# Gate logits of the first mixture layer: row sums divided between ScalarE and VectorE, with new buffer roles, semaphore counts and release of the shared scratch

A Trainium2 kernel in raw Bass, reviewed for correctness before it was run.

## The reference

~~~python
import numpy as np
import jax
import jax.numpy as jnp
def _softmax(x, axis=-1):
    return jax.nn.softmax(x, axis=axis)
def _gelu(x):
    return jax.nn.gelu(x, approximate=True)
def _silu(x):
    return jax.nn.silu(x)
def _sigmoid(x):
    return jax.nn.sigmoid(x)
def _layernorm(x, axis=-1, eps=1e-05):
    m = jnp.mean(x, axis=axis, keepdims=True)
    v = jnp.var(x, axis=axis, keepdims=True)
    return (x - m) / jnp.sqrt(v + eps)
def _scatter_add(tgt, idx, src, axis=0):
    return tgt.at[idx].add(src)
def _segment_sum(src, seg, n):
    return jax.ops.segment_sum(src, seg, n)
kernel_name = 'mk_adj_ffn_d2_adj_r2_1c24be'
def setup_inputs(seed: int=0):
    np.random.seed(seed)
    _w = jnp.asarray
    def _rec_inputs():
        import jax
        import jax.numpy as jnp
        _gk = jax.random.key(seed)
        x = -0.0005207 + 1.001 * jax.random.normal(jax.random.fold_in(_gk, 1), (4096, 128), jnp.float32)
        _a = jax.random.bernoulli(jax.random.fold_in(_gk, 2), 0.000488281, (4096, 4096))
        _a = jnp.logical_or(_a, jnp.swapaxes(_a, -1, -2))
        _a = jnp.logical_or(_a, jnp.eye(4096, dtype=bool))
        _af = _a.astype(jnp.float32)
        _af = _af * jax.random.uniform(jax.random.fold_in(_gk, 3), (4096, 4096), jnp.float32, 0.05, 1)
        adj = _af
        return (x, adj)
    x, adj = _rec_inputs()
    def _L0_gnn_setup():
        import jax, jax.numpy as jnp
        import numpy as np
        THRESH = 1e-06
        EPS = 1e-08
        LN_EPS = 1e-05
        def _layer(h, M, W_in, b_in, W_out, b_out, W_self, b_self, gamma, beta):
            A = M / (jnp.sum(M, axis=0, keepdims=True) + EPS)
            mask = A > THRESH
            W = jnp.where(mask, A, 0.0)
            T = h @ W_in + b_in
            weighted_sum = jnp.einsum('ji,jd->id', W, T)
            weight_sum = jnp.sum(W, axis=0)
            has_edge = jnp.any(mask, axis=0)
            agg = jnp.where(has_edge[:, None], weighted_sum / (weight_sum[:, None] + EPS), T)
            agg = agg @ W_out + b_out
            out = agg + (h @ W_self + b_self)
            mu = jnp.mean(out, axis=-1, keepdims=True)
            var = jnp.mean(jnp.square(out - mu), axis=-1, keepdims=True)
            out = (out - mu) * jax.lax.rsqrt(var + LN_EPS) * gamma + beta
            return out
        key = jax.random.key(seed)
        ks = jax.random.split(key, 16)
        N, D_IN, D_H, D_OUT = (4096, 128, 256, 128)
        s = 0.05
        return {'node_features': jax.random.normal(ks[0], (N, D_IN), jnp.float32), 'mobility_matrix': jax.random.uniform(ks[1], (N, N), jnp.float32), 'W_in1': jax.random.normal(ks[2], (D_IN, D_H)) * s, 'b_in1': jnp.zeros((D_H,)), 'W_out1': jax.random.normal(ks[3], (D_H, D_H)) * s, 'b_out1': jnp.zeros((D_H,)), 'W_self1': jax.random.normal(ks[4], (D_IN, D_H)) * s, 'b_self1': jnp.zeros((D_H,)), 'g1': jnp.ones((D_H,)), 'be1': jnp.zeros((D_H,)), 'W_in2': jax.random.normal(ks[5], (D_H, D_OUT)) * s, 'b_in2': jnp.zeros((D_OUT,)), 'W_out2': jax.random.normal(ks[6], (D_OUT, D_OUT)) * s, 'b_out2': jnp.zeros((D_OUT,)), 'W_self2': jax.random.normal(ks[7], (D_H, D_OUT)) * s, 'b_self2': jnp.zeros((D_OUT,)), 'g2': jnp.ones((D_OUT,)), 'be2': jnp.zeros((D_OUT,))}
    _L0_gnn_all = _L0_gnn_setup()
    _L0_gnn_in = {k: v for k, v in _L0_gnn_all.items() if k in ('W_in1', 'b_in1', 'W_out1', 'b_out1', 'W_self1', 'b_self1', 'g1', 'be1', 'W_in2', 'b_in2', 'W_out2', 'b_out2', 'W_self2', 'b_self2', 'g2', 'be2')}
    del _L0_gnn_all
    def _L0_ffn_setup():
        import math
        import jax, jax.numpy as jnp
        import numpy as np
        CAPACITY_FACTOR = 1.25
        key = jax.random.key(seed)
        ks = jax.random.split(key, 5)
        B, L, D, F, E = (8, 4096, 128, 512, 8)
        h = jax.random.normal(ks[0], (B, L, D), dtype=jnp.float32)
        gate_w = jax.random.normal(ks[1], (D, E), dtype=jnp.float32) * 0.02
        gate_b = jnp.zeros((E,), dtype=jnp.float32)
        w1 = jax.random.normal(ks[2], (E, D, F), dtype=jnp.float32) * (1.0 / math.sqrt(D))
        b1 = jnp.zeros((E, F), dtype=jnp.float32)
        w2 = jax.random.normal(ks[3], (E, F, D), dtype=jnp.float32) * (1.0 / math.sqrt(F))
        b2 = jnp.zeros((E, D), dtype=jnp.float32)
        return {'h': h, 'gate_w': gate_w, 'gate_b': gate_b, 'w1': w1, 'b1': b1, 'w2': w2, 'b2': b2}
    _L0_ffn_all = _L0_ffn_setup()
    _L0_ffn_in = {k: v for k, v in _L0_ffn_all.items() if k in ('gate_w', 'gate_b', 'w1', 'b1', 'w2', 'b2')}
    del _L0_ffn_all
    def _L1_gnn_setup():
        import jax, jax.numpy as jnp
        import numpy as np
        N = 5000
        F = 128
        key = jax.random.key(seed)
        k1, k2 = jax.random.split(key)
        x = jax.random.normal(k1, (N, F), dtype=jnp.float32)
        A = jax.random.uniform(k2, (N, N), dtype=jnp.float32)
        W = jnp.ones((F,), dtype=jnp.float32)
        return {'input': x, 'A': A, 'W': W}
    _L1_gnn_all = _L1_gnn_setup()
    _L1_gnn_in = {k: v for k, v in _L1_gnn_all.items() if k in ('W',)}
    del _L1_gnn_all
    def _L1_ffn_setup():
        import jax, jax.numpy as jnp
        import numpy as np
        B, T, IN_DIM = (64, 128, 128)
        HID, OUT_DIM = (256, 128)
        N_LAYERS, N_EXPERTS, N_SHARED = (2, 16, 1)
        key = jax.random.key(seed)
        ks = jax.random.split(key, 10)
        s = 0.02
        x = jax.random.normal(ks[0], (B, T, IN_DIM), dtype=jnp.float32)
        route_id = jax.random.randint(ks[1], (B,), 0, N_EXPERTS)
        Wi = jax.random.normal(ks[2], (HID, IN_DIM), dtype=jnp.float32) * s
        bi = jnp.zeros((HID,), dtype=jnp.float32)
        Wr = jax.random.normal(ks[3], (N_LAYERS, N_EXPERTS, HID, HID), dtype=jnp.float32) * s
        br = jax.random.normal(ks[4], (N_LAYERS, N_EXPERTS, HID), dtype=jnp.float32) * s
        Ws = jax.random.normal(ks[5], (N_LAYERS, N_SHARED, HID, HID), dtype=jnp.float32) * s
        bs = jax.random.normal(ks[6], (N_LAYERS, N_SHARED, HID), dtype=jnp.float32) * s
        Wo = jax.random.normal(ks[7], (OUT_DIM, HID), dtype=jnp.float32) * s
        bo = jnp.zeros((OUT_DIM,), dtype=jnp.float32)
        return {'x': x, 'route_id': route_id, 'Wi': Wi, 'bi': bi, 'Wr': Wr, 'br': br, 'Ws': Ws, 'bs': bs, 'Wo': Wo, 'bo': bo}
    _L1_ffn_all = _L1_ffn_setup()
    _L1_ffn_in = {k: v for k, v in _L1_ffn_all.items() if k in ('route_id', 'Wi', 'bi', 'Wr', 'br', 'Ws', 'bs', 'Wo', 'bo')}
    del _L1_ffn_all
    return {'x': x, 'adj': adj, 'L0_gnn_W_in1': _L0_gnn_in['W_in1'], 'L0_gnn_b_in1': _L0_gnn_in['b_in1'], 'L0_gnn_W_out1': _L0_gnn_in['W_out1'], 'L0_gnn_b_out1': _L0_gnn_in['b_out1'], 'L0_gnn_W_self1': _L0_gnn_in['W_self1'], 'L0_gnn_b_self1': _L0_gnn_in['b_self1'], 'L0_gnn_g1': _L0_gnn_in['g1'], 'L0_gnn_be1': _L0_gnn_in['be1'], 'L0_gnn_W_in2': _L0_gnn_in['W_in2'], 'L0_gnn_b_in2': _L0_gnn_in['b_in2'], 'L0_gnn_W_out2': _L0_gnn_in['W_out2'], 'L0_gnn_b_out2': _L0_gnn_in['b_out2'], 'L0_gnn_W_self2': _L0_gnn_in['W_self2'], 'L0_gnn_b_self2': _L0_gnn_in['b_self2'], 'L0_gnn_g2': _L0_gnn_in['g2'], 'L0_gnn_be2': _L0_gnn_in['be2'], 'L0_ffn_gate_w': _L0_ffn_in['gate_w'], 'L0_ffn_gate_b': _L0_ffn_in['gate_b'], 'L0_ffn_w1': _L0_ffn_in['w1'], 'L0_ffn_b1': _L0_ffn_in['b1'], 'L0_ffn_w2': _L0_ffn_in['w2'], 'L0_ffn_b2': _L0_ffn_in['b2'], 'L1_gnn_W': _L1_gnn_in['W'], 'L1_ffn_route_id': _L1_ffn_in['route_id'], 'L1_ffn_Wi': _L1_ffn_in['Wi'], 'L1_ffn_bi': _L1_ffn_in['bi'], 'L1_ffn_Wr': _L1_ffn_in['Wr'], 'L1_ffn_br': _L1_ffn_in['br'], 'L1_ffn_Ws': _L1_ffn_in['Ws'], 'L1_ffn_bs': _L1_ffn_in['bs'], 'L1_ffn_Wo': _L1_ffn_in['Wo'], 'L1_ffn_bo': _L1_ffn_in['bo']}
def reference(x, adj, L0_gnn_W_in1, L0_gnn_b_in1, L0_gnn_W_out1, L0_gnn_b_out1, L0_gnn_W_self1, L0_gnn_b_self1, L0_gnn_g1, L0_gnn_be1, L0_gnn_W_in2, L0_gnn_b_in2, L0_gnn_W_out2, L0_gnn_b_out2, L0_gnn_W_self2, L0_gnn_b_self2, L0_gnn_g2, L0_gnn_be2, L0_ffn_gate_w, L0_ffn_gate_b, L0_ffn_w1, L0_ffn_b1, L0_ffn_w2, L0_ffn_b2, L1_gnn_W, L1_ffn_route_id, L1_ffn_Wi, L1_ffn_bi, L1_ffn_Wr, L1_ffn_br, L1_ffn_Ws, L1_ffn_bs, L1_ffn_Wo, L1_ffn_bo):
    import jax
    import jax.numpy as jnp
    def _L0_gnn_ref(node_features, mobility_matrix, W_in1, b_in1, W_out1, b_out1, W_self1, b_self1, g1, be1, W_in2, b_in2, W_out2, b_out2, W_self2, b_self2, g2, be2):
        import jax, jax.numpy as jnp
        import numpy as np
        THRESH = 1e-06
        EPS = 1e-08
        LN_EPS = 1e-05
        def _layer(h, M, W_in, b_in, W_out, b_out, W_self, b_self, gamma, beta):
            A = M / (jnp.sum(M, axis=0, keepdims=True) + EPS)
            mask = A > THRESH
            W = jnp.where(mask, A, 0.0)
            T = h @ W_in + b_in
            weighted_sum = jnp.einsum('ji,jd->id', W, T)
            weight_sum = jnp.sum(W, axis=0)
            has_edge = jnp.any(mask, axis=0)
            agg = jnp.where(has_edge[:, None], weighted_sum / (weight_sum[:, None] + EPS), T)
            agg = agg @ W_out + b_out
            out = agg + (h @ W_self + b_self)
            mu = jnp.mean(out, axis=-1, keepdims=True)
            var = jnp.mean(jnp.square(out - mu), axis=-1, keepdims=True)
            out = (out - mu) * jax.lax.rsqrt(var + LN_EPS) * gamma + beta
            return out
        h = _layer(node_features, mobility_matrix, W_in1, b_in1, W_out1, b_out1, W_self1, b_self1, g1, be1)
        h = jax.nn.relu(h)
        h = _layer(h, mobility_matrix, W_in2, b_in2, W_out2, b_out2, W_self2, b_self2, g2, be2)
        h = jax.nn.relu(h)
        return h
    def _L0_ffn_ref(h, gate_w, gate_b, w1, b1, w2, b2):
        import math
        import jax, jax.numpy as jnp
        import numpy as np
        CAPACITY_FACTOR = 1.25
        B, L, D = h.shape
        E = gate_w.shape[1]
        T = B * L
        C = max(1, math.ceil(CAPACITY_FACTOR * T / E))
        x = h.reshape(T, D)
        logits = x @ gate_w + gate_b
        probs = jax.nn.softmax(logits, axis=-1)
        idx = jnp.argmax(probs, axis=-1)
        prb = jnp.take_along_axis(probs, idx[:, None], axis=1)[:, 0]
        one_hot = jax.nn.one_hot(idx, E, dtype=jnp.float32)
        pos = (jnp.cumsum(one_hot, axis=0) * one_hot).sum(-1).astype(jnp.int32) - 1
        kept = pos < C
        pos_safe = jnp.where(kept, pos, C)
        buf = jnp.zeros((E, C, D), dtype=h.dtype).at[idx, pos_safe].set(x, mode='drop')
        hmid = jax.nn.relu(jnp.einsum('ecd,edf->ecf', buf, w1) + b1[:, None, :])
        ybuf = jnp.einsum('ecf,efd->ecd', hmid, w2) + b2[:, None, :]
        pos_g = jnp.minimum(pos, C - 1)
        y_tok = ybuf[idx, pos_g] * (prb * kept)[:, None]
        y = y_tok.reshape(B, L, D)
        y = jnp.nan_to_num(y, nan=0.0, posinf=10000.0, neginf=-10000.0)
        return y
    def _L1_gnn_ref(input, A, W):
        import jax, jax.numpy as jnp
        import numpy as np
        N = 5000
        F = 128
        hidden = input * W
        return A @ hidden
    def _L1_ffn_ref(x, route_id, Wi, bi, Wr, br, Ws, bs, Wo, bo):
        import jax, jax.numpy as jnp
        import numpy as np
        B, T, IN_DIM = (64, 128, 128)
        HID, OUT_DIM = (256, 128)
        N_LAYERS, N_EXPERTS, N_SHARED = (2, 16, 1)
        flat = x.reshape(-1, x.shape[-1])
        n_tok = flat.shape[0]
        route = jnp.repeat(route_id, n_tok // route_id.shape[0])
        h = jax.nn.relu(flat @ Wi.T + bi)
        n_layers, n_experts = (Wr.shape[0], Wr.shape[1])
        for l in range(n_layers):
            shared = (jnp.einsum('nd,shd->snh', h, Ws[l]) + bs[l][:, None, :]).mean(axis=0)
            routed = jnp.zeros_like(h)
            for e in range(n_experts):
                ye = h @ Wr[l, e].T + br[l, e]
                routed = routed + jnp.where((route == e)[:, None], ye, 0.0)
            h = jax.nn.relu(shared + routed + h)
        out = h @ Wo.T + bo
        return out.reshape(*x.shape[:-1], out.shape[-1])
    x = x + _L0_gnn_ref(_layernorm(x, axis=-1), adj, L0_gnn_W_in1, L0_gnn_b_in1, L0_gnn_W_out1, L0_gnn_b_out1, L0_gnn_W_self1, L0_gnn_b_self1, L0_gnn_g1, L0_gnn_be1, L0_gnn_W_in2, L0_gnn_b_in2, L0_gnn_W_out2, L0_gnn_b_out2, L0_gnn_W_self2, L0_gnn_b_self2, L0_gnn_g2, L0_gnn_be2)
    x = x + _L0_ffn_ref(_layernorm(x, axis=-1)[None], L0_ffn_gate_w, L0_ffn_gate_b, L0_ffn_w1, L0_ffn_b1, L0_ffn_w2, L0_ffn_b2)[0]
    x = x + _L1_gnn_ref(_layernorm(x, axis=-1), adj, L1_gnn_W)
    x = x + _L1_ffn_ref(_layernorm(x, axis=-1)[None], L1_ffn_route_id, L1_ffn_Wi, L1_ffn_bi, L1_ffn_Wr, L1_ffn_br, L1_ffn_Ws, L1_ffn_bs, L1_ffn_Wo, L1_ffn_bo)[0]
    return x
_drawn_inputs = setup_inputs
def setup_inputs(seed=0):
    import zlib
    import numpy as np
    out = dict(_drawn_inputs(seed))
    spreads = {'L0_gnn_b_in1': (0.0, 0.1),
     'L0_gnn_b_out1': (0.0, 0.1),
     'L0_gnn_b_self1': (0.0, 0.1),
     'L0_gnn_g1': (1.0, 0.2),
     'L0_gnn_be1': (0.0, 0.1),
     'L0_gnn_b_in2': (0.0, 0.1),
     'L0_gnn_b_out2': (0.0, 0.1),
     'L0_gnn_b_self2': (0.0, 0.1),
     'L0_gnn_g2': (1.0, 0.2),
     'L0_gnn_be2': (0.0, 0.1),
     'L0_ffn_gate_b': (0.0, 0.1),
     'L0_ffn_b1': (0.0, 0.8),
     'L0_ffn_b2': (0.0, 0.711),
     'L1_gnn_W': (1.0, 0.2),
     'L1_ffn_bi': (0.0, 0.8),
     'L1_ffn_bo': (0.0, 0.1)}
    factors = {'L1_ffn_Wi': 3.341,
     'L1_ffn_Wr': 7.205,
     'L1_ffn_br': 8.0,
     'L1_ffn_Ws': 7.185,
     'L1_ffn_bs': 8.0}
    for name, (base, spread) in spreads.items():
        noise = np.random.default_rng([zlib.crc32(name.encode()), seed]).standard_normal(out[name].shape)
        drawn = base * np.exp(spread * noise) if base else spread * noise
        out[name] = jnp.asarray(drawn.astype(out[name].dtype))
    for name, factor in factors.items():
        out[name] = (out[name] * factor).astype(out[name].dtype)
    return out
~~~

## The kernel before

This version passed the check below.

Parts that the change does not touch are left out, as marked.

~~~python
from contextlib import ExitStack
import concourse.bass as bass
from concourse import mybir
F32 = mybir.dt.float32
BF16 = mybir.dt.bfloat16
I8 = mybir.dt.int8
I32 = mybir.dt.int32
U32 = mybir.dt.uint32
ALU = mybir.AluOpType
ACT = mybir.ActivationFunctionType
AX = mybir.AxisListType
ds = bass.ds
P = 128
N = 4096
D = 128
DH = 256
NT = N // P
BT = 4
BW = BT * P
NB = N // BW
HT = NT // 2
HALF = HT * BW
QT = NT // 4
QUART = QT * BW
E1 = 8
F1 = 512
FK = F1 // P
CAP = -(-5 * N // (4 * E1))
CT = CAP // P
EPARTS = ((0, 3), (3, CT))
LPARTS = ((0, 2), (2, 4), (4, CT))
CHUNKS = ((0, 1), (1, 3), (3, 6), (6, 10), (10, 14), (14, 18), (18, 24), (24, 32))
FIRST = 1
XPARTS = tuple((t, t + BT) for t in range(0, NT, BT))
XC = len(XPARTS)
LAST = D - 1
WARM = 12
ROW = D + 2
E2 = 16
SEG = N // 64
SB = BW // SEG
KH = DH // P
L2 = 2
SH = SB // 2
NG = L2 * SB // SH
# ... lines 46 to 48 left out
THRESH = 1e-6
EPS = 1e-8
LN_EPS = 1e-5
GELU_SCALE = -4096.0
SUM_MAX = 4.0 / 4096.0 / THRESH
EMPTY_SCALE = -1024.0
INF = float("inf")
BIG = 1.0e4
NOWHERE = 1.0e6
CW = 2048
NC = HALF // CW
def build(nc, A, out):
    ctx = ExitStack()
    with ctx:
        def sb(name, shape, dt=F32):
            return ctx.enter_context(nc.sbuf_tensor(name, shape, dt))
        def pb(name, shape, dt=F32):
            return ctx.enter_context(nc.psum_tensor(name, shape, dt))
        def sem(name):
            return ctx.enter_context(nc.semaphore(name))
        thr_d = nc.dram_tensor("thr_d", [NB, BW], F32).ap()
        disp_d = nc.dram_tensor("disp_d", [E1 * CAP, ROW], F32).ap()
        y_d = nc.dram_tensor("y_d", [N, D], F32).ap()
        w_d = nc.dram_tensor("w_d", [L2 * E2, P, KH * DH], F32).ap()
        ring = [[sb(f"ring{s}{h}", [P, HALF]) for h in range(2)] for s in range(2)]
        S = sb("S", [P, NT * D])
        U = sb("U", [P, NT * D])
        R = sb("R", [P, NT * D])
# ... lines 77 to 80 left out
        W = sb("W", [P, 2 * DH + KH * 2 * D])
# ... lines 82 to 103 left out
        WORK = 24 * 256 + 88
# ... lines 105 to 107 left out
        pA, thr, aT = [part(BW * i, BW) for i in range(3)]
        hT = [part(BW * i, BW) for i in (3, 4)]
        own = part(5 * BW, BW)
        z1 = part(6 * BW, BT * DH)
        h1T = part(8 * BW, KH * BW)
        junk = part(10 * BW, CW // 4).bitcast(I8)
        turned_sums = part(11 * BW, BW)
        p2T, xb, o2, hnT, msk = [part(BW * i, BW) for i in range(5)]
        thr2 = [part(BW * (5 + i), BW) for i in range(2)]
        rows = part(7 * BW, BT * ROW)
        at = 7 * BW + BT * ROW
        g2, be2 = part(at, D), part(at + D, D)
        at += 2 * D
        lg, ex, sc, cw, w8, ends, gbc, shift = [part(at + 32 * i, 32) for i in range(8)]
        at += 256
        lmax, esum, slot_f, tok, over, limit = [part(at + 4 * i, 4) for i in range(6)]
        at += 24
        off, placed, gsum = [part(at + E1 * i, E1) for i in range(3)]
        at += 3 * E1
        idx = part(at, BT).bitcast(U32)
        at += 4
        oh = part(at, 16).bitcast(BF16)
        at += 16
        rb4 = part(at, 4)
        at += 4
        gate_rows = part(at, E1 * D)
        at += E1 * D
        gate_part = [part(at, BW), hnT, msk]
        assert at + BW <= WORK
        BY_ROWS = range(1, NB)
        HALVES = 2 * BT
        at = 0
        e_rows = [part(at + CT * ROW * i, CT * ROW) for i in range(2)]
        at += 2 * CT * ROW
        early = 7 * BW - (F1 + FK * D + D + FK)
        assert early >= at + F1 + FK * D and early >= 4 * BW
        e_w1 = [part(early, F1), part(at, F1)]
        e_w2 = [part(early + F1, FK * D), part(at + F1, FK * D)]
        at = 7 * BW
        e_b2 = [part(early + F1 + FK * D, D), part(at, D)]
        e_b1 = [part(early + F1 + FK * D + D, FK), part(at + D, FK)]
        at += D + FK
        e_idx = [part(at + 8 * i, CT).bitcast(U32) for i in range(2)]
        at += 16
        e_xT = U[:, 0:CAP]
        e_hm = U[:, CAP:(1 + FK) * CAP]
        e_y = [R[:, CAP * i:CAP * (i + 1)] for i in range(2)]
        e_lim, e_sub = [R[:, CAP * (2 + i):CAP * (3 + i)] for i in range(2)]
        e_odd = R[:, CAP * 4:CAP * 5].bitcast(I32)
        e_tags = [R[:, CAP * 5 + 2 * CT * i:CAP * 5 + 2 * CT * (i + 1)].rearrange("p (t c) -> p t c", t=CT, c=2) for i in range(2)]
        w_i = part(at, DH)
        at += DH
        w_o = part(at, KH * D)
        at += KH * D
        b_o = part(at, D)
        at += D
        b_i = part(at, KH)
        b_r = part(at + KH, L2 * KH * E2)
        at += KH + L2 * KH * E2
        b_s = part(at, L2 * KH)
        w_g = part(at + L2 * KH, 1)
# ... lines 169 to 181 left out
        SLICE = 4
        NS = L2 * E2 // SLICE
# ... lines 184 to 186 left out
        STORED = ((), (), (0,), (1,), (2, 3), (4,), (5, 6), (7,))
        HC = D // 2
        NQ = NT // 2
        QP = NQ // 4
        SW = BW // 2
# ... lines 192 to 210 left out
        SPLIT = range(1, NB)
# ... lines 212 to 216 left out
        HW = BW // 2
# ... lines 218 to 226 left out
        rstd3, nm3, ve3 = [e_rows[0][:, NT * i:NT * (i + 1)] for i in range(2, 5)]
        def tiles(ap, n=BT, w=D):
            return ap.rearrange("p (t d) -> p t d", t=n, d=w)
        sel = R[:, BW:BW + 1]
# ... lines 231 to 246 left out
        WEIGHTS = ((R[:, t_at:t_at + 1664 + KH], "first_weights"), (t_b1, "first_biases"), (b_us[:, D:2 * D], "b_out2_bc"),
                   (W_us[:, :, D:2 * D], "W_self2"), (gb1[:, :], "gb1"), (wgate[:, :], "gate_w"))
        zeros = U[:, 10 * ROW:10 * ROW + BW]
        FREE = -(-(10 * ROW + BW) // BW)
        NZ = N * D // (P * BW)
        FILLED = 16 * (NZ + 4)
# ... lines 253 to 255 left out
        PA = [pb(f"PA{i}", [P, BW]) for i in range(2)]
        SR = pb("SR", [P, BW])
        SM = pb("SM", [P, BW])
        T = [pb(f"T{i}", [P, BW]) for i in range(2)]
        O = [pb(f"O{i}", [P, BW]) for i in range(2)]
        HB = [PA[0], PA[1], SR, SM]
        LB = [SR, SM, O[0], O[1]]
        YB = [O[0], O[1], T[0]]
# ... lines 264 to 318 left out
        s_gate_rows = sem("s_gate_rows")
        s_gate_part = sem("s_gate_part")
        s_gate_sum = sem("s_gate_sum")
        s_gsum = sem("s_gsum")
        s_l2 = sem("s_l2")
        s_ex = sem("s_ex")
        s_oh = sem("s_oh")
# ... lines 326 to 339 left out
        s_wts3 = sem("s_wts3")
        s_yin = [sem(f"s_yin{c}") for c in range(len(CHUNKS))]
        s_mv3 = sem("s_mv3")
        s_rstd3 = sem("s_rstd3")
# ... lines 344 to 403 left out
        def store_half(eng, h):
            n = BT // 2
            at = (NB - 1) * BT + h * n
            eng.dma_start(out_t[:, at:at + n, :], tiles(ob[:, h * n * D:(h + 1) * n * D], n)).then_inc(s_last[h], 16)
        block = ctx.enter_context(nc.Block())
        @block.sync
        def _(sp):
# ... lines 411 to 450 left out
            def block_inputs(j, slot):
                sp.wait_ge(s_clean2, j - 1)
                alone(sp)
                sp.dma_start(thr2[slot][:, :], thr_d[ds(j, 1), :].to_broadcast([P, BW])).then_inc(s_thr2[slot], 16)
            def load_xb(j):
                sp.wait_ge(s_x1, j + 1)
                alone(sp)
                sp.dma_start(tiles(xb), x_t[:, ds(j * BT, BT), :]).then_inc(s_xb, 16)
            def tail_inputs():
                sp.wait_ge(s_u2u, 2 * NB)
# ... lines 461 to 463 left out
                sp.dma_start(gbc, A["gate_b_bc"]).then_inc(s_wts2, 16)
                sp.dma_start(gate_rows, A["gate_rows"]).then_inc(s_gate_rows, 16)
                sp.dma_start(w_s, A["WsT"]).then_inc(s_wself, 16)
            def refill2(j, slot):
                for n, q in enumerate(ORDER2):
                    if n < 3:
                        sp.wait_ge(s_quart2, (j - 2) * 3 + n + 1)
                    else:
                        sp.wait_ge(s_agg2, j - 1)
                    alone(sp)
                    load_quarter(sp, adjc, j, slot, q)
                    if n == 1:
                        if j == 2:
                            tail_inputs()
                        load_xb(j - 2)
                block_inputs(j, slot)
            for j in range(2, NB):
                refill2(j, 1 - j % 2)
            load_xb(NB - 2)
            for n, q in enumerate(ORDER2):
                if n < 3:
                    sp.wait_ge(s_quart2, (NB - 2) * 3 + n + 1)
                else:
                    sp.wait_ge(s_agg2, NB - 1)
                load_quarter(sp, adjT, 0, 1, q)
            load_xb(NB - 1)
            def load_weights(e, par):
                sp.dma_start(e_w1[par], A["w1"][ds(e, 1)].rearrange("o p f -> (o p) f")).then_inc(s_ein[par], 16)
                sp.dma_start(e_w2[par], A["w2"][ds(e, 1)].rearrange("o p f -> (o p) f")).then_inc(s_ein[par], 16)
                sp.dma_start(e_b1[par], A["b1"][ds(e, 1)].rearrange("o p f -> (o p) f")).then_inc(s_ein[par], 16)
                sp.dma_start(e_b2[par], A["b2_bc"][ds(e, 1)].rearrange("o p f -> (o p) f")).then_inc(s_ein[par], 16)
            sp.wait_ge(s_clean2, NB)
            alone(sp)
            for n, q in enumerate(ORDER2):
                if n == 2:
                    sp.wait_ge(s_gate_sum, (NB - 1) * HALVES)
                    alone(sp)
                    load_weights(0, 0)
                if n < 3:
                    sp.wait_ge(s_quart2, (NB - 1) * 3 + n + 1)
                else:
                    sp.wait_ge(s_agg2, NB)
                at = q % 2 * QUART
                sp.dma_start(ring[0][q // 2][:, at:at + QUART], A["Wr"][q // 2, :, at:at + QUART]).then_inc(s_ring[0][q], 16)
            sp.wait_ge(s_sc, 16 * NT)
            def load_rows(e, par):
                sp.dma_start(tiles(e_rows[par], CT, ROW), disp_t[:, ds(e * CT, CT), :]).then_inc(s_rin[par], 16)
            load_rows(0, 0)
            load_rows(1, 1)
            load_weights(1, 1)
            for dst, name in F2_INPUTS:
                sp.dma_start(dst, A[name]).then_inc(s_wts3, 16)
            for e in range(2, E1):
                sp.wait_ge(s_xTp, e - 1)
                sp.wait_ge(s_tags, e - 1)
                alone(sp)
                load_rows(e, e % 2)
                sp.wait_ge(s_ye, e)
                alone(sp)
                load_weights(e, e % 2)
                for i in STORED[e]:
                    sp.wait_ge(s_pre, i + 1)
                    alone(sp)
                    sp.dma_start(w_d[SLICE * i:SLICE * (i + 1)].rearrange("e p n -> p e n"), slice_of(i)).then_inc(s_wkept, 16)
            for par in range(2):
                sp.wait_ge(s_sc2[par], 16 * CT * E1 // 2)
            for c, (lo, hi) in enumerate(CHUNKS):
                sp.dma_start(tiles(R[:, lo * D:hi * D], hi - lo), y_t[:, lo:hi, :]).then_inc(s_yin[c], 16)
            def load_group(k, g):
                if k > 1:
# ... lines 534 to 539 left out
            def refill3(b, q):
# ... lines 541 to 547 left out
                load_quarter(sp, adjT, b, 1, q)
            sp.wait_ge(s_wts3, 16 * len(F2_INPUTS))
            sp.wait_ge(s_wkept, 16 * NS)
            refill3(1, 0)
# ... lines 552 to 576 left out
        def _(act):
            def check(k, q):
                slot = slot_of(k)
                if q == 0 and k >= 2:
                    act.wait_ge(s_bad, k - 1)
                    alone(act)
# ... lines 583 to 601 left out
                last.then_inc(s_z, 1)
            def relu_h1(k):
                if k == 0:
                    act.wait_ge(s_wts, 16 * len(WEIGHTS))
                act.wait_ge(s_zT, k + 1)
                for f in range(KH):
                    last = nc.scalar.activation(h1T[:, f * BW:(f + 1) * BW], T[f][:, :], ACT.Relu,
                                                bias=gb1[:, KH + f:KH + f + 1], scale=gb1[:, f:f + 1])
                last.then_inc(s_h1T, 1)
            act.wait_ge(s_const, 1)
            for q in range(4):
                check(0, q)
            evac_hT(0)
            for k in range(1, NB):
                evac_hT(k)
                check(k, 0)
                check(k, 1)
                normalise(k - 1)
                relu_h1(k - 1)
                check(k, 2)
                check(k, 3)
            normalise(NB - 1)
            relu_h1(NB - 1)
            def step2(k, slot, rnd, prev, nxt):
                if not prev:
                    return
                act.wait_ge(s_agg2, k)
                act.wait_ge(s_t2, k)
                nc.scalar.copy(p2T, PA[1 - slot][:, :]).then_inc(s_p2, 1)
                if k in BY_ROWS:
                    for n in range(HALVES):
                        act.wait_ge(s_gate_part, (k - 1) * HALVES + n + 1)
                        alone(act)
                        part_of = gate_part[n % len(gate_part)]
                        for i in range(E1 // 2):
                            some = part_of[:, i * D:(i + 1) * D]
                            at = n * (E1 // 2) + i
                            last = nc.scalar.activation(some, some, ACT.Copy, accum_out=lg[:, at:at + 1])
                        last.then_inc(s_gate_sum, 1)
                else:
                    act.wait_ge(s_hn2p, 1)
                    nc.scalar.copy(hnT, T[1][:, :]).then_inc(s_hn2T, 1)
                if k == NB:
                    act.wait_ge(s_shift, 1)
                    for t in range(BT):
                        at = (NB - 1) * BW + t * D
                        last = nc.scalar.activation(rows[:, t * ROW:t * ROW + D], S[:, at:at + D], ACT.Identity,
                                                    bias=placed[:, BT + t:BT + t + 1], scale=rstd[:, t:t + 1])
                    last.then_inc(s_rows, 1)
                act.wait_ge(s_l2, k)
                nc.scalar.activation(ex, lg, ACT.Exp).then_inc(s_ex, 1)
            peeled(act, step2, lambda k: step2(k, 0, 0, True, False))
            def expert(e, par):
                act.wait_ge(s_xTp, e + 1)
                nc.scalar.copy(e_xT[:, 0:BW], T[0][:, :])
                nc.scalar.copy(e_xT[:, BW:CAP], T[1][:, 0:CAP - BW]).then_inc(s_xT, 1)
                act.wait_ge(s_ein[par], (e // 2 + 1) * 64)
                if e == E1 - 1:
                    for n, (lo, hi) in enumerate(LPARTS):
                        for f in range(FK):
                            q = n * FK + f
                            act.wait_ge(s_h1, e * (2 * FK) + q + 1)
                            nc.scalar.activation(e_hm[:, f * CAP + lo * P:f * CAP + hi * P], HB[q % 4][:, 0:(hi - lo) * P],
                                                 ACT.Relu, bias=e_b1[par][:, f:f + 1]).then_inc(s_hm, 1)
                    return
                for q in range(2 * FK):
                    f, c = q // 2, q % 2
# ... lines 669 to 671 left out
            for e in range(E1):
                expert(e, e % 2)
            act.wait_ge(s_wts3, 16 * len(F2_INPUTS))
            act.wait_ge(s_fin2, 1)
            for c, (lo, hi) in enumerate(CHUNKS):
# ... lines 677 to 702 left out
            def step3(k, slot, rnd, prev, nxt):
# ... lines 704 to 720 left out
                for n in range(L2 * SB):
                    l, s = n // SB, n % SB
                    dst = (h_b, h_a)[l]
                    if n == SB and k in SPLIT:
                        act.wait_ge(s_cross, k)
                        nc.scalar.copy(Eh, PA[0][:, 0:SW])
# ... lines 727 to 747 left out
        def _(pool):
# ... lines 749 to 758 left out
            def inv_sqrt(n, var, s_in, at_in, s_out, nth, ve=ve, rstd=rstd):
# ... lines 760 to 763 left out
                alone(pool)
                nc.gpsimd.tensor_tensor(rstd[:, 0:n], ve[:, 0:n], neg_half[:, 0:1].to_broadcast([P, n]), ALU.pow).then_inc(s_out, 1)
            mv8 = tiles(mv[:, :], 8, 2)
            nc.gpsimd.memset(at_last, 0.0)
            for c, (lo, hi) in enumerate(XPARTS):
                inv_sqrt(hi - lo, tiles(mv0, NT, 2)[:, lo:hi, 1], s_mv0, c + 1, s_rstd0, c + 1, ve0[:, lo:hi], rstd0[:, lo:hi])
            nc.gpsimd.memset(at_last[:, LAST:D], 1.0)
            nc.gpsimd.affine_select(out=sel, in_=sel, compare_op=ALU.not_equal, fill=1.0, base=-LAST,
# ... lines 772 to 780 left out
            pool.drain()
            nc.gpsimd.memset(tiles(fill, 10, ROW)[:, :, D + 1], NOWHERE).then_inc(s_zero, 1)
            def moments(k):
                pool.wait_ge(s_mv, k + 1)
# ... lines 785 to 787 left out
                alone(pool)
                nc.gpsimd.tensor_tensor(rstd[:, 0:BT], ve[:, 0:BT], neg_half[:, 0:1].to_broadcast([P, BT]), ALU.pow)
                pool.drain()
                nc.gpsimd.tensor_tensor(nm, nm, rstd[:, 0:BT], ALU.mult).then_inc(s_rstd, 1)
            def own_T2(k):
                pool.wait_ge(s_u2u, 2 * k + 2)
                alone(pool)
                at = cols_of(k)
                nc.gpsimd.tensor_tensor(tiles(own), tiles(U[:, at]), ne[:, blk(k) * BT:(blk(k) + 1) * BT].unsqueeze(2).to_broadcast([P, BT, D]), ALU.mult)
                pool.drain()
                nc.gpsimd.tensor_tensor(R[:, at], R[:, at], own, ALU.add).then_inc(s_own, 1)
# ... lines 799 to 808 left out
            def step2(k, slot, rnd, prev, nxt):
                if not prev:
                    return
                for nth in (2 * k - 1, 2 * k):
                    pool.wait_ge(s_mv2, nth)
                    alone(pool)
                    nc.gpsimd.tensor_tensor(rstd[:, 0:BT], ve[:, 0:BT], neg_half[:, 0:1].to_broadcast([P, BT]), ALU.pow).then_inc(s_rstd2, 1)
                pool.wait_ge(s_idx, k)
                if k == NB:
# ... lines 818 to 833 left out
            for c, (lo, hi) in enumerate(CHUNKS):
                pool.wait_ge(s_mv3, c + 1)
                alone(pool)
                power = nc.gpsimd.tensor_tensor(rstd3[:, lo:hi], ve3[:, lo:hi], neg_half[:, 0:1].to_broadcast([P, hi - lo]), ALU.pow)
                if c < FIRST:
                    power.then_inc(s_rstd3, 1)
# ... lines 840 to 844 left out
            def store_rows(k):
                pool.wait_ge(s_out, k + 1)
                alone(pool)
                nc.gpsimd.dma_start(out_t[:, ds((k - 1) * BT, BT), :], tiles(ob)).then_inc(s_stored, 16)
            def add_bias(k, normed):
                pool.wait_ge(s_hn3, normed)
                alone(pool)
                nc.gpsimd.tensor_tensor(tiles(x3_of(k)), tiles(x3_of(k)), b_o.unsqueeze(1).to_broadcast([P, BT, D]), ALU.add).then_inc(s_x3b, 1)
            first_power = 8 + XC
            for k in range(1, NB):
# ... lines 855 to 858 left out
            for h in range(2):
                some = slice(h * H2, (h + 1) * H2)
                inv_sqrt(H2, mv8[:, some, 1], s_mv4, NB + h, s_rstd4, first_power + NB + h, ve[:, some], rstd[:, some])
            store_rows(NB - 1)
            add_bias(NB, NB + 1)
        @block.vector
        def _(dve):
            mv8 = tiles(mv[:, :], 8, 2)
            def stats(tile_of, n, first=0):
                for t in range(first, n):
# ... lines 869 to 910 left out
            def verdict(k):
# ... lines 912 to 914 left out
                alone(dve)
                nc.vector.tensor_reduce(cdiff, csum[slot_of(k)], AX.X, ALU.add)
                dve.drain()
                nc.vector.tensor_reduce(smax, sumc, AX.X, ALU.max)
                nc.vector.tensor_scalar(bad1, cdiff, 0.0, None, ALU.not_equal)
                dve.drain()
                nc.vector.scalar_tensor_tensor(bad, smax, SUM_MAX, bad1, ALU.is_ge, ALU.add).then_inc(s_bad, 1)
                nc.vector.tensor_tensor(tiles(empties), identb.unsqueeze(1).to_broadcast([P, BT, P]), nn.unsqueeze(2).to_broadcast([P, BT, P]),
                                        ALU.mult).then_inc(s_diag, 1)
            def row_of_sums(src):
                nc.vector.transpose(fix_turn, src)
                dve.drain()
                nc.vector.tensor_reduce(pA[:, 0:16], fix_turn.rearrange("p (b j) -> p b j", b=16, j=32), AX.X, ALU.add)
                dve.drain()
                for r in range(1, 4):
                    nc.vector.tensor_copy(pA[0:32, 16 * r:16 * r + 16], pA[32 * r:32 * r + 32, 0:16])
                dve.drain()
                nc.vector.tensor_reduce(tot, pA[0:32, 0:64].rearrange("p (r b) -> p b r", r=4, b=16), AX.X, ALU.add)
                dve.drain()
                nc.vector.tensor_copy(fix_turn[0:32, :].rearrange("p (b j) -> p b j", b=16, j=32), tot.unsqueeze(2).to_broadcast([32, 16, 32]))
                dve.drain()
                nc.vector.transpose(fix_acc[0:32, :], fix_turn[0:32, :])
# ... lines 937 to 993 left out
            def self_rows(k):
                for u in range(2):
                    dve.wait_ge(s_self, k * 2 + u + 1)
                    alone(dve)
                    some = slice(u * 2 * DH, (u + 1) * 2 * DH)
                    nc.vector.tensor_copy(z1[:, some], O[u][:, :]).then_inc(s_zpre, 1)
                dve.drain()
            def out_tiles(k):
# ... lines 1002 to 1013 left out
            def layer2_inputs(k):
                dve.drain()
                for u in range(2):
# ... lines 1017 to 1019 left out
                    cols = slice(blk(k) * BW + u * 2 * D, blk(k) * BW + (u + 1) * 2 * D)
                    if blk(k) == FREE - 1 and u == 0:
                        dve.wait_ge(s_fill, FILLED)
                        alone(dve)
                    nc.vector.tensor_tensor(tiles(U[:, cols], 2), src[:, :, 0:D], b_us[:, 0:D].unsqueeze(1).to_broadcast([P, 2, D]), ALU.add)
                    nc.vector.tensor_tensor(tiles(R[:, cols], 2), src[:, :, D:2 * D], b_us[:, D:2 * D].unsqueeze(1).to_broadcast([P, 2, D]),
                                            ALU.add).then_inc(s_u2u, 1)
            def aggregate(k):
# ... lines 1028 to 1045 left out
            def fold_weights():
                dve.wait_ge(s_wts, 16 * len(WEIGHTS))
                alone(dve)
                for kk in range(KH):
                    nc.vector.tensor_scalar(t_in1d[:, kk * P:(kk + 1) * P], t_in1T[:, kk * P:(kk + 1) * P],
                                            t_in1T[:, kk * P + LAST:kk * P + LAST + 1], None, ALU.subtract)
                dve.drain()
                nc.vector.tensor_copy(tiles(t_in1d, KH, P)[:, :, LAST], t_bin1).then_inc(s_wprep, 1)
                nc.vector.tensor_tensor(b_us[:, D:2 * D], b_us[:, D:2 * D], t_bs2, ALU.add)
                dve.wait_ge(s_wprod, 1)
                nc.vector.tensor_copy(W_s1, SR[:, 0:DH])
                nc.vector.tensor_copy(W_io, O[0][:, 0:DH])
                nc.vector.tensor_copy(W_us[:, :, 0:D], tiles(O[1][:, 0:2 * D], KH))
                nc.vector.tensor_copy(b_us[:, 0:D], O[1][:, 2 * D:3 * D]).then_inc(s_wready, 1)
                dve.drain()
# ... lines 1061 to 1095 left out
            def e3(ap):
                return tiles(ap, BT, E1)
            def bce(ap):
                return ap.unsqueeze(2).to_broadcast([P, BT, E1])
            def bct(ap):
                return ap.unsqueeze(1).to_broadcast([P, BT, E1])
            rows3 = tiles(rows, BT, ROW)
            def normed_rows(x1, tiles_of):
                for t in tiles_of:
                    nc.vector.tensor_scalar(rows[:, t * ROW:t * ROW + D], x1[t], mv8[:, t, 0:1], rstd[:, t:t + 1], ALU.subtract, ALU.mult)
            def add_branch(k):
                j = k - 1
                nc.vector.tensor_copy(rb4, rb[:, ds(j * BT, BT)])
                dve.wait_ge(s_t2, k + 1)
                alone(dve)
                dve.drain()
                for t in range(BT):
                    c = slice(t * D, (t + 1) * D)
                    last = nc.vector.scalar_tensor_tensor(o2[:, c], T[0][:, c], rb4[:, t:t + 1], R[:, ds(j * BW + t * D, D)], ALU.mult, ALU.add)
                last.then_inc(s_t2u, 1)
                dve.drain()
                ot = [o2[:, t * D:(t + 1) * D] for t in range(BT)]
                lnorm_stats(lambda t: ot[t])
                for t in range(BT):
                    nc.vector.scalar_tensor_tensor(ot[t], ot[t], mv8[:, t, 0:1], g2, ALU.subtract, ALU.mult)
                dve.drain()
                lnorm_scale(k, 0)
                for t in range(BT):
                    nc.vector.scalar_tensor_tensor(ot[t], ot[t], rstd[:, t:t + 1], be2, ALU.mult, ALU.add)
                dve.drain()
                dve.wait_ge(s_xb, k * 16)
                alone(dve)
                x1 = S[:, ds(j * BW, BW)]
                nc.vector.scalar_tensor_tensor(x1, o2, 0.0, xb, ALU.max, ALU.add).then_inc(s_x1, 1)
                dve.drain()
            def gate_products(k, x1, halves):
                half = E1 // 2
                if k == 1 and halves[0] == 0:
                    dve.wait_ge(s_gate_rows, 16)
                    alone(dve)
                for n in halves:
                    t, h = n // 2, n % 2
                    if n >= len(gate_part):
                        dve.wait_ge(s_gate_sum, (k - 1) * HALVES + n + 1 - len(gate_part))
                        alone(dve)
                    nc.vector.tensor_tensor(tiles(gate_part[n % len(gate_part)], half), x1[t].unsqueeze(1).to_broadcast([P, half, D]),
                                            tiles(gate_rows[:, h * half * D:(h + 1) * half * D], half), ALU.mult).then_inc(s_gate_part, 1)
            def route(k):
                j = k - 1
                if k > 1:
                    dve.wait_ge(s_sc, (k - 1) * (16 * BT))
                    alone(dve)
                x1 = [S[:, ds(j * BW + t * D, D)] for t in range(BT)]
                if k in BY_ROWS:
                    gate_products(k, x1, range(0, 3))
                lnorm_stats(lambda t: x1[t])
                if k in BY_ROWS:
                    gate_products(k, x1, range(3, 4))
                nc.vector.tensor_tensor(e3(shift), bct(gsum), bce(mv8[:, 0:BT, 0]), ALU.mult)
                nc.vector.tensor_copy(rows3[:, :, D + 1], tok)
                if k == NB:
                    nc.vector.tensor_scalar(placed[:, 0:BT], mv8[:, 0:BT, 0], -1.0, None, ALU.mult)
                dve.drain()
                lnorm_scale(k, 1)
                nc.vector.tensor_tensor(e3(shift), e3(shift), bce(rstd[:, 0:BT]), ALU.mult)
                if k == NB:
                    nc.vector.tensor_tensor(placed[:, BT:2 * BT], placed[:, 0:BT], rstd[:, 0:BT], ALU.mult).then_inc(s_shift, 1)
                else:
                    gate_products(k, x1, range(4, 5))
                    normed_rows(x1, range(BT))
                    gate_products(k, x1, range(5, HALVES))
                dve.drain()
                nc.vector.tensor_tensor(shift, gbc, shift, ALU.subtract)
                if k in BY_ROWS:
                    dve.wait_ge(s_gate_sum, k * HALVES)
                    alone(dve)
                    nc.vector.tensor_tensor(e3(lg), e3(lg), bce(rstd[:, 0:BT]), ALU.mult)
                else:
                    dve.wait_ge(s_lg, 1)
                    alone(dve)
                    nc.vector.tensor_tensor(e3(lg), e3(SR[:, 0:BT * E1]), bce(rstd[:, 0:BT]), ALU.mult)
                if k < NB:
                    nc.vector.tensor_scalar(tok, tok, float(BW), None, ALU.add)
                dve.drain()
                nc.vector.tensor_tensor(lg, lg, shift, ALU.add)
                dve.drain()
                nc.vector.tensor_reduce(lmax, e3(lg), AX.X, ALU.max)
                dve.drain()
                nc.vector.tensor_tensor(e3(sc), e3(lg), bce(lmax), ALU.is_equal)
                dve.drain()
                nc.vector.tensor_tensor(sc, sc, w8, ALU.mult)
                nc.vector.tensor_tensor(e3(lg), e3(lg), bce(lmax), ALU.subtract).then_inc(s_l2, 1)
                dve.drain()
                nc.vector.tensor_reduce(over, e3(sc), AX.X, ALU.max)
                dve.drain()
                nc.vector.tensor_tensor(e3(oh), e3(sc), bce(over), ALU.is_equal).then_inc(s_oh, 1)
                dve.drain()
                nc.vector.tensor_tensor(cw, ends, oh, ALU.mult)
                dve.wait_ge(s_ex, k)
                alone(dve)
                nc.vector.tensor_reduce(esum, e3(ex), AX.X, ALU.add)
                dve.drain()
                nc.vector.tensor_reduce(limit, e3(cw), AX.X, ALU.add)
                nc.vector.reciprocal(rows3[:, :, D], esum)
                dve.drain()
# ... lines 1201 to 1209 left out
                dve.drain()
                nc.vector.tensor_reduce(slot_f, e3(cw), AX.X, ALU.add)
                dve.drain()
                nc.vector.tensor_tensor(over, slot_f, limit, ALU.is_gt)
                dve.drain()
                nc.vector.scalar_tensor_tensor(idx, over, NOWHERE, slot_f, ALU.mult, ALU.add).then_inc(s_idx, 1)
                if k < NB:
                    nc.vector.tensor_reduce(placed, SM[:, BT * E1:2 * BT * E1].rearrange("p (t e) -> p e t", t=BT, e=E1), AX.X, ALU.add)
                    dve.drain()
                    nc.vector.tensor_tensor(off, off, placed, ALU.add)
# ... lines 1220 to 1249 left out
            def tags(e, par):
                dve.wait_ge(s_rin[par], (e // 2 + 1) * 16)
                alone(dve)
                nc.vector.tensor_copy(e_tags[par], tiles(e_rows[par], CT, ROW)[:, :, D:D + 2]).then_inc(s_tags, 1)
                dve.drain()
            def expert(e, par, rnd):
                def read(n):
                    lo, hi = parts_of(e)[n]
                    dve.wait_ge(s_yp, e * 2 + n + 1)
                    alone(dve)
                    return nc.vector.tensor_tensor(tiles(e_y[par][:, lo * D:hi * D], hi - lo), tiles(YB[n][:, 0:(hi - lo) * D], hi - lo),
                                                   e_b2[par].unsqueeze(1).to_broadcast([P, hi - lo, D]), ALU.add)
                def scale(n):
                    for q in range(*parts_of(e)[n]):
# ... lines 1264 to 1299 left out
                else:
                    for n in range(len(LPARTS)):
                        read(n)
                        dve.drain()
                        scale(n)
                        finite(n)
            def add_self(i):
                l = i // (NS // L2)
                if i % 2 == 0:
                    dve.wait_ge(s_ring[0][i // 2], 16 * 8)
                    alone(dve)
                shared = w_s[:, l * KH * DH:(l + 1) * KH * DH].unsqueeze(1).to_broadcast([P, SLICE, KH * DH])
                nc.vector.tensor_tensor(slice_of(i), slice_of(i), shared, ALU.add).then_inc(s_pre, 1)
            for e in range(2):
# ... lines 1314 to 1316 left out
            for e in range(E1):
# ... lines 1318 to 1320 left out
                if e + 4 < NS:
                    add_self(e + 4)
            dve.wait_ge(s_wts3, 16 * len(F2_INPUTS))
            for l in range(L2):
                for kk in range(KH):
# ... lines 1326 to 1332 left out
            def moments_y(c):
# ... lines 1334 to 1341 left out
                dve.drain()
                last = nc.vector.tensor_scalar(ve3[:, lo:hi], tiles(mv3, NT, 2)[:, lo:hi, 1], LN_EPS, None, ALU.add)
                if c >= FIRST:
                    last = nc.vector.tensor_scalar(nm3[:, lo:hi], tiles(mv3, NT, 2)[:, lo:hi, 0], -1.0, None, ALU.mult)
                last.then_inc(s_mv3, 1)
                dve.drain()
            moments_y(0)
            for c in range(1, len(CHUNKS)):
                moments_y(c)
                if c == FIRST:
# ... lines 1352 to 1365 left out
            def relu_rows(k, g):
# ... lines 1367 to 1369 left out
                for m in range(KH):
                    src = (T, PA)[g % 2][m][:, 0:SH * SEG]
                    bias = b_last[:, l * KH + m, s:s + SH].unsqueeze(2).to_broadcast([P, SH, SEG])
                    add = nc.vector.tensor_tensor(tiles(group_rows(g, m), SH, SEG), tiles(src, SH, SEG), bias, ALU.add)
                    if m == 0:
                        add.then_inc(s_la, 1)
# ... lines 1376 to 1402 left out
            def row_forms():
                dve.wait_ge(s_wkept, 16 * NS)
                alone(dve)
                dve.wait_ge(s_hid2, len(CHUNKS) - FIRST)
                alone(dve)
                nc.vector.tensor_tensor(T1, B12, B11, ALU.subtract)
# ... lines 1409 to 1449 left out
            def add_outer(b):
# ... lines 1451 to 1459 left out
                else:
                    dve.drain()
                    for half, some in ((Eh, slice(0, SW)), (Fh, slice(SW, BW))):
                        nc.vector.scalar_tensor_tensor(oT[:, some], PA[1][:, some], w_g[:, 0:1], half, ALU.mult, ALU.add).then_inc(s_oT, 1)
            def aggregate_rows(k):
                x3 = x3_of(k)
# ... lines 1466 to 1540 left out
        def _(pe):
# ... lines 1542 to 1626 left out
            FIRST_PIECES = ((29, turn_h, 0), (30, lambda k: weight_products(), 0))
# ... lines 1628 to 1950 left out
def kernel(**inputs):
# ... lines 1952 to 1964 left out
    L = {
# ... lines 1966 to 1981 left out
        "gate_b_bc": _np.tile(bc(g["L0_ffn_gate_b"]), (1, BT)),
# ... lines 1983 to 1999 left out
    for name, a in L.items():
        a = _np.ascontiguousarray(a)
        arrays[f"in_{name}"] = a
        A[name] = nc.dram_tensor(f"in_{name}", a.shape, _mybir.dt.from_np(a.dtype), kind="ExternalInput").ap()
    out = nc.dram_tensor("out_x", (N, D), F32, kind="ExternalOutput").ap()
# ... lines 2005 to 2008 left out
~~~

## The change

For blocks 1 to NB-1 the gate logits are formed as elementwise products of a token tile with the gate rows, followed by a sum over the feature dimension. The change divides that summing. ScalarE keeps experts 0 to 3 of each tile through `accum_out`, while VectorE sums experts 4 to 7 itself with `tensor_reduce`. ScalarE's products alternate between two buffers, the third buffer becomes private to VectorE, and the handshake falls from eight steps per block to four. The early load of expert 0's weights, which reuses part of that third buffer, now waits on `s_l2`, which VectorE raises after its last use of the buffer.

~~~diff
--- before.py
+++ after.py
@@ -134,9 +134,8 @@
         at += E1 * D
         gate_part = [part(at, BW), hnT, msk]
         assert at + BW <= WORK
         BY_ROWS = range(1, NB)
-        HALVES = 2 * BT
         at = 0
         e_rows = [part(at + CT * ROW * i, CT * ROW) for i in range(2)]
         at += 2 * CT * ROW
         early = 7 * BW - (F1 + FK * D + D + FK)
@@ -495,9 +494,9 @@
             sp.wait_ge(s_clean2, NB)
             alone(sp)
             for n, q in enumerate(ORDER2):
                 if n == 2:
-                    sp.wait_ge(s_gate_sum, (NB - 1) * HALVES)
+                    sp.wait_ge(s_l2, NB - 1)
                     alone(sp)
                     load_weights(0, 0)
                 if n < 3:
                     sp.wait_ge(s_quart2, (NB - 1) * 3 + n + 1)
@@ -628,15 +627,14 @@
                 act.wait_ge(s_agg2, k)
                 act.wait_ge(s_t2, k)
                 nc.scalar.copy(p2T, PA[1 - slot][:, :]).then_inc(s_p2, 1)
                 if k in BY_ROWS:
-                    for n in range(HALVES):
-                        act.wait_ge(s_gate_part, (k - 1) * HALVES + n + 1)
+                    for t in range(BT):
+                        act.wait_ge(s_gate_part, (k - 1) * BT + t + 1)
                         alone(act)
-                        part_of = gate_part[n % len(gate_part)]
                         for i in range(E1 // 2):
-                            some = part_of[:, i * D:(i + 1) * D]
-                            at = n * (E1 // 2) + i
+                            some = gate_part[t % 2][:, i * D:(i + 1) * D]
+                            at = t * E1 + i
                             last = nc.scalar.activation(some, some, ACT.Copy, accum_out=lg[:, at:at + 1])
                         last.then_inc(s_gate_sum, 1)
                 else:
                     act.wait_ge(s_hn2p, 1)
@@ -1127,31 +1125,33 @@
                 alone(dve)
                 x1 = S[:, ds(j * BW, BW)]
                 nc.vector.scalar_tensor_tensor(x1, o2, 0.0, xb, ALU.max, ALU.add).then_inc(s_x1, 1)
                 dve.drain()
-            def gate_products(k, x1, halves):
+            def gate_products(k, x1, t):
                 half = E1 // 2
-                if k == 1 and halves[0] == 0:
+                x1_t = x1[t].unsqueeze(1).to_broadcast([P, half, D])
+                if k == 1 and t == 0:
                     dve.wait_ge(s_gate_rows, 16)
                     alone(dve)
-                for n in halves:
-                    t, h = n // 2, n % 2
-                    if n >= len(gate_part):
-                        dve.wait_ge(s_gate_sum, (k - 1) * HALVES + n + 1 - len(gate_part))
-                        alone(dve)
-                    nc.vector.tensor_tensor(tiles(gate_part[n % len(gate_part)], half), x1[t].unsqueeze(1).to_broadcast([P, half, D]),
-                                            tiles(gate_rows[:, h * half * D:(h + 1) * half * D], half), ALU.mult).then_inc(s_gate_part, 1)
+                if t >= 2:
+                    dve.wait_ge(s_gate_sum, (k - 1) * BT + t - 1)
+                    alone(dve)
+                nc.vector.tensor_tensor(tiles(gate_part[t % 2], half), x1_t, tiles(gate_rows[:, 0:half * D], half), ALU.mult).then_inc(s_gate_part, 1)
+                nc.vector.tensor_tensor(tiles(gate_part[2], half), x1_t, tiles(gate_rows[:, half * D:E1 * D], half), ALU.mult)
+                dve.drain()
+                nc.vector.tensor_reduce(lg[:, t * E1 + half:(t + 1) * E1], tiles(gate_part[2], half), AX.X, ALU.add)
+                dve.drain()
             def route(k):
                 j = k - 1
                 if k > 1:
                     dve.wait_ge(s_sc, (k - 1) * (16 * BT))
                     alone(dve)
                 x1 = [S[:, ds(j * BW + t * D, D)] for t in range(BT)]
                 if k in BY_ROWS:
-                    gate_products(k, x1, range(0, 3))
+                    gate_products(k, x1, 0)
                 lnorm_stats(lambda t: x1[t])
                 if k in BY_ROWS:
-                    gate_products(k, x1, range(3, 4))
+                    gate_products(k, x1, 1)
                 nc.vector.tensor_tensor(e3(shift), bct(gsum), bce(mv8[:, 0:BT, 0]), ALU.mult)
                 nc.vector.tensor_copy(rows3[:, :, D + 1], tok)
                 if k == NB:
                     nc.vector.tensor_scalar(placed[:, 0:BT], mv8[:, 0:BT, 0], -1.0, None, ALU.mult)
@@ -1160,15 +1160,15 @@
                 nc.vector.tensor_tensor(e3(shift), e3(shift), bce(rstd[:, 0:BT]), ALU.mult)
                 if k == NB:
                     nc.vector.tensor_tensor(placed[:, BT:2 * BT], placed[:, 0:BT], rstd[:, 0:BT], ALU.mult).then_inc(s_shift, 1)
                 else:
-                    gate_products(k, x1, range(4, 5))
+                    gate_products(k, x1, 2)
                     normed_rows(x1, range(BT))
-                    gate_products(k, x1, range(5, HALVES))
+                    gate_products(k, x1, 3)
                 dve.drain()
                 nc.vector.tensor_tensor(shift, gbc, shift, ALU.subtract)
                 if k in BY_ROWS:
-                    dve.wait_ge(s_gate_sum, k * HALVES)
+                    dve.wait_ge(s_gate_sum, k * BT)
                     alone(dve)
                     nc.vector.tensor_tensor(e3(lg), e3(lg), bce(rstd[:, 0:BT]), ALU.mult)
                 else:
                     dve.wait_ge(s_lg, 1)
~~~

## The check

The check is the build for the chip, then a run in the instruction-level simulator with its race detector on. The run must end, and the outputs must be finite and agree with the reference within bounds. The ways it can end:

A. it passes
B. a data race: two accesses to the same memory (SBUF, PSUM or DRAM) that nothing orders, a PSUM bank conflict among them
C. a semaphore race: a wait that different increments can meet, or an increment or clear that is not ordered with a wait and can change what the wait sees
D. deadlock or hang: instructions wait on each other for ever, whether the build finds the cycle, the simulator stops, or the run times out
E. NaN or inf turns up in an output or on the way
F. wrong values: finite, but they differ from the reference by more than the check allows
G. a read of memory that was never written or still holds another tile's data, or an access out of bounds
H. the build refuses the kernel: no space, an operand or instruction that the hardware rules do not allow, or a check of the builder such as low-precision accumulation
I. the chip stops the program with an error

## The review, before the run

**Early weight load over `msk` (the riskiest place).** `early` = 3584 - 1156 = 2428, so `e_w1[0]` covers columns 2428 to 2940. `msk`, which is `gate_part[2]`, covers 2048 to 2560, so the two overlap in 132 columns.
- ScalarE no longer touches `msk`. The last accesses are VectorE's multiply and `tensor_reduce` for t=3 of `route(7)`, followed by `dve.drain()`.
- The seventh `s_l2` increment sits on the `lg` minus `lmax` subtraction in `route(7)`, after further drains. `sp.wait_ge(s_l2, NB - 1)` therefore covers both accesses.
- Before that increment VectorE has waited for `s_gate_sum >= k * BT`, so everything the old wait ordered is still ordered, transitively.
- The other columns of the load lie in `thr2`, behind the unchanged `s_clean2` wait.

**Deadlock through that wait.** Between `dve.wait_ge(s_gate_sum, k * BT)` and the `s_l2` increment `route` has no other semaphore wait. The sync engine is only held slightly longer than before. The inputs of block 7, including `load_xb(NB - 2)`, are issued earlier in its program.

**Counts.** `s_gate_part` rises once per tile, so by 4 per block. ScalarE waits for `(k - 1) * BT + t + 1`, which is 1 to 4 in block 1 and 25 to 28 in block 7. `s_gate_sum` also rises 4 per block, and the closing wait is `k * BT`. `s_l2` still has one increment per `route`. All the shown uses of `HALVES` are replaced.

**`gate_part[0]` and `gate_part[1]`.** Tile 2 reuses buffer 0 after `s_gate_sum >= (k-1)*4 + 1`, so tile 0 has been summed. Tile 3 reuses buffer 1 after `(k-1)*4 + 2`, so tile 1 has been summed. Tiles 0 and 1 of the next block follow the previous route's wait for all four. ScalarE has passed its own earlier waits without needing anything VectorE produces after tile 1, so no cycle forms.

**`gate_part[2]` between tiles.** The order is multiply, drain, reduce, drain. That closes the read-after-write inside a tile and the write-after-read into the next one. The Trainium skill's VectorE page warns that back-to-back VectorE instructions are not safe for a dependent read; the explicit drains answer that here. The buffer is first and last occupied at the same places in `route` as before, so an outside user of `msk` sees no longer window.

**`lg`, now with two writers.** ScalarE writes columns `t*8` to `t*8+3`, and VectorE writes `t*8+4` to `t*8+7`. The bytes are disjoint and together cover all 32 columns.
- The new hazard is VectorE overwriting `lg` while ScalarE's `Exp` of the previous block still reads it. `dve.wait_ge(s_ex, k)` in the previous `route` closes it.
- ScalarE's writes for block k follow its own `s_l2 >= k-1` wait, so VectorE's earlier reads are finished.
- The scaling by `rstd` reads ScalarE's half after `s_gate_sum` and VectorE's half after drains.

**Shapes and layout.** `tiles(gate_part[2], half)` is [128, 4, 128], and reducing over X gives [128, 4], the width of the destination slice. `gate_rows[:, half * D:E1 * D]` holds experts 4 to 7, matching those columns. The old index `(2t+h)*4+i` equals the new one. Everything is fp32 in SBUF and starts at partition 0.

**Last block.** `k == NB` is outside `BY_ROWS`, and the `else` branch excludes it, so no gate product is issued there. That block takes all its logits from `SR`.

**Numerics.** Only the summation order of four experts can change. An error near 1e-7 against logits of a few tenths could flip an argmax only at an extreme near tie. Over 4096 tokens the expected number of flips is well under one in a hundred.

**Least trust.** The `s_l2` release deserves it, because it replaces a direct ScalarE signal with a transitive one. The chain above holds.

Chances: A 92%, B 2.5%, C 0.5%, D 1.2%, E 0.4%, F 2%, G 0.5%, H 0.7%, I 0.2%.

Forecast: A

## The result

The version passed the check. It also gave the right result on a Trainium2 chip.

## An earlier try

An earlier version of this change failed with a data race:

~~~text
RaceCondition: Single-core race (core 0)
WRITE(work) without proper synchronization with prior op READ(work) which is DVE instruction #958, but this WRITE is only synchronized with DVE instructions through #956. The current op is SDMA packets on HWDGE queue of SP (qSPDynamicHW) engines 0,1,2,3,4,5,6,7,8,9,10,11,12,13,14,15 (#119 on engine 0).
Prior Instruction I-10023 : DVE TensorReduce out=[dt.float32@work_set+4388:[[6232, 128], [1, 4]]] in=[dt.float32@work_set+2048:[[6232, 128], [128, 4], [1, 128]]] op=AluOpType.add axis=AxisListType.X 
Current Instruction I-277 :  SP DMACopy out=[dt.float32@work_set+2428:[[6232, 128], [1, 512]]] in=[dt.float32@in_w1_set:[[512, 128], [1, 512]]] queue=qSPDynamicHW mode=Copy oob_is_err=True cce_op=AluOpType.bypass single_packet=False ant_dge_precooked=True  update:S[s_ein0]+=16
~~~

From that version to this one:

~~~diff
--- before.py
+++ after.py
@@ -489,19 +489,19 @@
             def load_weights(e, par):
                 sp.dma_start(e_w1[par], A["w1"][ds(e, 1)].rearrange("o p f -> (o p) f")).then_inc(s_ein[par], 16)
                 sp.dma_start(e_w2[par], A["w2"][ds(e, 1)].rearrange("o p f -> (o p) f")).then_inc(s_ein[par], 16)
                 sp.dma_start(e_b1[par], A["b1"][ds(e, 1)].rearrange("o p f -> (o p) f")).then_inc(s_ein[par], 16)
                 sp.dma_start(e_b2[par], A["b2_bc"][ds(e, 1)].rearrange("o p f -> (o p) f")).then_inc(s_ein[par], 16)
             sp.wait_ge(s_clean2, NB)
             alone(sp)
             for n, q in enumerate(ORDER2):
                 if n == 2:
-                    sp.wait_ge(s_gate_sum, (NB - 1) * BT)
+                    sp.wait_ge(s_l2, NB - 1)
                     alone(sp)
                     load_weights(0, 0)
                 if n < 3:
                     sp.wait_ge(s_quart2, (NB - 1) * 3 + n + 1)
                 else:
                     sp.wait_ge(s_agg2, NB)
                 at = q % 2 * QUART
                 sp.dma_start(ring[0][q // 2][:, at:at + QUART], A["Wr"][q // 2, :, at:at + QUART]).then_inc(s_ring[0][q], 16)
             sp.wait_ge(s_sc, 16 * NT)
~~~

## Why

**Release of the shared scratch.** This is the place the earlier try decides.
- `early` is 3584 - 1156 = 2428. `e_w1[0]` takes columns 2428 to 2939 of the work area, and `msk` (`gate_part[2]`) takes 2048 to 2559. They share 132 columns.
- In the code shown, ScalarE was the last reader of `msk` in a block before the change, so `s_gate_sum` was the right release. Now VectorE writes and reads it alone.

The earlier try kept `sp.wait_ge(s_gate_sum, (NB - 1) * BT)`, a wait for 28. ScalarE's 28th increment needs `s_gate_part` at 28 and nothing later from VectorE. VectorE raises that on the first multiply of tile 3, before the second multiply writes `msk` and before the reduce reads it. Nothing ordered those two before the DMA.

The tool reports exactly that read. The reduce reads `work_set+2048`, and the copy writes `work_set+2428`. The reduce's output column is 4388. `lg` starts at 3584 + 520 + 256 = 4360, so the output is `lg[:, 28:32]`, which is tile 3.

The overlap covers product columns 380 to 511: the last four of expert 6 and all of expert 7. What values that would have given was not run.

The passing version waits with `sp.wait_ge(s_l2, NB - 1)`. `route` raises `s_l2` once per block, on `nc.vector.tensor_tensor(e3(lg), e3(lg), bce(lmax), ALU.subtract).then_inc(s_l2, 1)`. The seventh increment comes from `route(7)`, after the reduce of tile 3 and several `dve.drain()` lines. The same route has also passed `dve.wait_ge(s_gate_sum, k * BT)` by then, so ScalarE's reads of the other two buffers remain ordered. The two versions differ only in this wait, so it is what removed the reported race.

**No cycle from the later wait.** In code order, SP issues `load_xb(NB - 2)` before it reaches the `s_l2` wait, and `route(7)` needs no later load that is visible above. The run ended.

**Alternating buffers.** Tile t reuses `gate_part[t % 2]` after `s_gate_sum` has reached `(k - 1) * BT + t - 1`: the first increment of the block for tile 2, the second for tile 3. These are the increments for tiles 0 and 1. A wait one lower would let VectorE overwrite products still being summed (not run).

**Two writers of `lg`.** ScalarE writes columns 8t to 8t+3 and VectorE writes 8t+4 to 8t+7, which together cover 32 columns. `dve.wait_ge(s_ex, k)` keeps the next block's VectorE sums behind ScalarE's `Exp`. ScalarE's next sums follow its own `act.wait_ge(s_l2, k)`.

**`msk` within a tile.** Multiply, `dve.drain()`, reduce, `dve.drain()` order the accesses. Dropping either drain was not run.

**Not settled.** No run isolates the drains, the `s_gate_sum` offsets or the `s_ex` wait. The earlier try shows one race and not whether it hid others; the pass shows that none was reported afterwards. Nothing shown says whether the new split is faster.

## On a chip

A simulator pass leaves open whether an explicit drain is enough between dependent VectorE instructions on silicon: the Trainium skill's VectorE page reports stale reads when two such instructions follow each other with no semaphore, while its PSUM page says a drain waits until the engine is idle. The right result on a Trainium2 chip agrees with the drains being enough there, but it does not exercise every timing.

## The review in hindsight

The forecast was right. The deciding step was to compute the 132-column overlap of `e_w1[0]` and `msk`, see that "ScalarE no longer touches `msk`", and follow VectorE from its last reduce to the seventh `s_l2` increment. The tool message of the earlier try confirms both addresses, 2048 and 2428. The review also checked that `s_l2` still covers what `s_gate_sum` had ordered, which is the other half of the argument.

One sentence is loose: "The buffer is first and last occupied at the same places in `route` as before, so an outside user of `msk` sees no longer window." The position in the code is similar, but the last reader moved from ScalarE to VectorE. Measured by semaphores, `s_gate_sum` no longer closes the window: its last increment of the block can come before the reduce of tile 3, which is the race of the earlier try. The review's own first section names the new last reader and the wait that covers it, so the forecast did not suffer.

The review did not spell out why a rescaled `s_gate_sum` wait would fail. That is visible in `gate_products`: `.then_inc(s_gate_part, 1)` sits on the first multiply, before both accesses to `gate_part[2]`.

## What to carry to other kernels

When a change moves the last read of a shared buffer to another engine, look for every later user of those bytes, aliases under other names included, and check that its wait cannot be met before the new last read has finished. Adjusting the old semaphore's count may not be enough: here 28 was the correct count of a signal that no longer covered the buffer. A replacement signal must also carry, directly or through waits before it, whatever the old one ordered for the neighbouring bytes, unless something else, such as another wait of the later user, already orders that.
